# A change to a kernel

A Trainium2 kernel in raw Bass. Each change is traced through the code before it is run; then its result is given, and at the end why.

## The inputs

From the reference program:

~~~python
kernel_name = 'mk_conv_attn_hybrid_d4_conv_nhwc128_r4_fb3479'
~~~

The reference program's inputs, by name, type and shape:

~~~text
x: float32 [4, 16, 16, 32]
L0_conv_w_qkv: float32 [32, 96]
L0_conv_b_qkv: float32 [96]
L0_conv_w_dw: float32 [96, 1, 3, 3]
L0_conv_b_dw: float32 [96]
L0_conv_pconv_off_w: float32 [4, 8, 8, 3, 3]
L0_conv_w_off: float32 [4, 18, 32]
L0_conv_b_off: float32 [4, 18]
L0_conv_pconv_mask_w: float32 [8, 8, 3, 3]
L0_conv_w_mask: float32 [9, 32]
L0_conv_b_mask: float32 [9]
L0_conv_w_proj: float32 [32, 32]
L0_conv_b_proj: float32 [32]
L1_conv_reduction_kernel: float32 [32, 4]
L1_conv_attention_kernel: float32 [4, 4]
L1_conv_conv_kernels: float32 [4, 3, 3, 32, 32]
L1_conv_bias: float32 [4, 32]
L1_conv_bn_scale: float32 [32]
L1_conv_bn_bias: float32 [32]
L1_conv_bn_mean: float32 [32]
L1_conv_bn_var: float32 [32]
L2_attn_Wq: float32 [32, 32]
L2_attn_Wk: float32 [32, 32]
L2_attn_Wv: float32 [32, 32]
L2_ffn_router_w: float32 [32, 8]
L2_ffn_router_b: float32 [8]
L2_ffn_expert_w: float32 [8, 32, 32]
L2_ffn_expert_b: float32 [8, 32]
L3_attn_mask: bool [4, 1024]
L3_attn_wq_w: float32 [512, 32]
L3_attn_wq_b: float32 [512]
L3_attn_wk_w: float32 [512, 32]
L3_attn_wk_b: float32 [512]
L3_attn_wv_w: float32 [512, 32]
L3_attn_wv_b: float32 [512]
L3_attn_dense_w: float32 [32, 512]
L3_attn_dense_b: float32 [32]
L3_ffn_sigma: float32 [16]
L3_ffn_phi: float32 [1024, 16]
L3_ffn_M_u: float32 [4, 3, 32, 32]
L3_ffn_M_phi_plus: float32 [4, 16, 32, 32]
L3_ffn_M_phi_minus: float32 [4, 16, 32, 32]
L3_ffn_log_weights: float32 [4]
L3_ffn_gumbel: float32 [4]
~~~

## The kernel

This version passes the check below. Parts that the changes do not touch are left out, as marked.

~~~python
from contextlib import ExitStack
import concourse.bass as bass
from concourse import mybir
F32 = mybir.dt.float32
BF16 = mybir.dt.bfloat16
ALU = mybir.AluOpType
ACT = mybir.ActivationFunctionType
AX = mybir.AxisListType
P = 128
B, H, W, C = 4, 16, 16, 32
N = H * W
NH = N // P
T = B * NH
# ... lines 14 to 20 left out
NHEAD, D = 16, 32
HG = NHEAD * D // P
NF = 16
KU = 3
NSC = 4
STU = 2 * NF * D + KU * D
# ... lines 27 to 29 left out
BANK = 512
CST = (("ident", P), ("bmask", B), ("base", NH * 2 * J), ("boff", NOFF), ("pidx", 2), ("cs", 2 * NH),
# ... lines 32 to 34 left out
FRONT = (("wqkv", 3 * P), ("wdw", 27), ("bqkv", 3), ("bdw", 3), ("select", P), ("bmask8", B))
# ... lines 36 to 41 left out
XT = P + 1
LAGS = P + XT
PARITY = 2 * 3 * (P // 2)
TURN = (("cs_out", N), ("expand", NHEAD * D))
NPART = 3 * NHEAD
def width(block):
    return sum(n for _, n in block)
def columns(tensor, block):
    out, at = {}, 0
# ... lines 51 to 54 left out
class Steps:
    def __init__(self, semaphore, names):
        self.sem, self.names, self.said = semaphore, names.split(), 0
        assert len(set(self.names)) == len(self.names)
    def __getitem__(self, name):
        return self.names.index(name) + 1
    def step(self, name):
        assert self.names[self.said] == name, (self.names[self.said], name)
        self.said += 1
        return 1
def hybrid(nc, x_ch, cst_d, front_d, pw_d, l1_d, attk_d, l2_d, moe_d, moeb_d, l3w_d, l3b_d, l3_d, turn_d, sigma_d, stu_d, toep_d, parity_d, out, DBG=()):
    with ExitStack() as ctx:
        def sb(name, shape, dt=F32):
            return ctx.enter_context(nc.sbuf_tensor(name, shape, dt))
        def sem(name):
            return ctx.enter_context(nc.semaphore(name))
# ... lines 71 to 90 left out
        c, f, p1, p2, p3 = columns(cst, CST), columns(front, FRONT), columns(l1, L1), columns(l2, L2), columns(l3, L3)
        ident = c["ident"]
        identb = sb("identb", [P, P], BF16)
# ... lines 94 to 97 left out
        var_eps = sb("var_eps", [P, T])
        rstd = sb("rstd", [P, T])
# ... lines 100 to 115 left out
        arena = sb("arena", [P, 15296])
# ... lines 117 to 138 left out
        lsum = sb("lsum", [P, T])
        lneg = sb("lneg", [P, T])
        lvar = sb("lvar", [P, T])
        ln = sb("ln", [P, T * C])
# ... lines 143 to 168 left out
        ar_v, toep = arena[:, 8192:8192 + KU * N], arena[:, 8960:8960 + NF * LAGS + XT]
        att_ch, y1, x2, ctx_n, qc, kc, vt, ln_ch, x4d, x5p = (
# ... lines 171 to 182 left out
        turns = columns(late[:, 3072:3072 + width(TURN)], TURN)
# ... lines 184 to 187 left out
        den_ch, oc = late[0:32, 6912:6912 + T * P], late[0:2 * D, 7936:7936 + T * P]
# ... lines 189 to 192 left out
        parity = late3[:, 2608:2608 + PARITY]
        x3t, x4t, x5t, x6t = (late3[:, 1024 + i * N:1024 + (i + 1) * N] for i in range(4))
        lcen, lsq = comp[:, 0:T * C], comp[:, T * C:2 * T * C]
# ... lines 196 to 198 left out
        parts, stack1, stack2 = indexb[:, 0:1024], indexb[:, 1024:2048], indexb[:, 2048:3072]
        wmix_bd, rgt = late2[:, 2816:2816 + K2 * P], late2[:, 3968:3968 + T * E * E]
        ps = ctx.enter_context(nc.psum_tensor("ps", [P, 8, BANK], F32))
        d_x, d_cst, d_front, d_pw, d_l1, d_l2, d_moe, d_l3, d_stu, d_toep, d_parity, d_late, d_out = (
            sem("loaded_" + n) for n in ("x", "cst", "front", "pw", "l1", "l2", "moe", "l3", "stu", "toep", "parity", "late", "out"))
        v0 = Steps(sem("vector_front"), "identb neg1 pos1 base stats moments eps xg comp0 comp1 "
                   + " ".join(f"q{t}" for t in range(K2)) + " s20 s21 s30 s31 "
                   + " ".join(f"k{t} v{t}" for t in range(K2))
                   + " pos gate clamp near0 near1 near index rest0 rest1 rest2 rest3 low0 low1 low2 low3"
                   + " away hat0a hat0 gate1 sigmoid maskx hatm w4")
        a0 = Steps(sem("scalar_front"), "q k v s00 s01 s10 s11 qtok high0 high1 high2 high3 mid0 mid1 mid2 mid3"
                   " sigexp hat1a hat1")
        t0 = Steps(sem("tensor_front"), "comp q k v select offsets qtok table0 table1 table2 table3")
# ... lines 212 to 218 stand in the diff
        s_gp = sem("samples_in_psum")
        s_ge = sem("samples_copied")
        s_un = sem("unit_gathered")
        s_pk = sem("keys_product")
        s_pv = sem("values_product")
        s_px = sem("attention_exp")
        def unit_steps(u):
# ... lines 226 to 235 left out
        v1 = Steps(sem("vector_units"), " ".join(n for u in range(T + 3) for n in unit_steps(u)) + " inv att")
        t2 = Steps(sem("tensor_conv"), "attT proj poolred katt conv x2T")
        a2 = Steps(sem("scalar_conv"), "attT poolred kexp y1")
        v2 = Steps(sem("vector_conv"), "x1 stats moments eps xpad pool poolbd kmax kneg kinv katt mix0 mix1 mix2 mix3"
                   " mixbd0 mixbd1 mixbd2 bmix bsum binv bcent bshift x2 x2t")
        LN = "sum cen sq var eps ln "
        STACK = "ph pr pl s1b s2b "
        v3 = Steps(sem("vector_attn"), LN + "kc score0 " + " ".join(f"score{b + 1} first{b} second{b} neg{b}" for b in range(B - 1))
                   + f" first{B - 1} second{B - 1} neg{B - 1} sinv pt1 pt3 ctx x3")
        a3 = Steps(sem("scalar_attn"), "lnT qc vt " + " ".join(f"exp{b} exp{B + b}" for b in range(B)) + " pt0 pt2")
        t3 = Steps(sem("tensor_attn"), "lnT qc kc vt score0 score1 score2 score3 pt0 pt1 pt2 pt3 pv")
        v4 = Steps(sem("vector_moe"), LN + STACK + "rlog rgt req reqlt rsum rank rmax rsub chosen esel esum einv gated y ynorm x4")
        a4 = Steps(sem("scalar_moe"), "pm pd s1a s2a experts rexp")
        t4 = Steps(sem("tensor_moe"), "st0 st1 experts")
        v5 = Steps(sem("vector_linear"), LN + "cs0 cs1 " + STACK
# ... lines 251 to 270 stand in the diff
        q_mid = q_flat[:, W + 1:W + 1 + N]
        q_st = q_stack.rearrange("p (s y x) -> p s y x", s=2, y=H)
        xp = x1_pad[:].rearrange("p (y x) -> p y x", y=HP)
        kvv = kv[:].rearrange("p (j n) -> p j n", j=2)
        tabv = table[:].rearrange("p (q r s k d) -> p q r s k d", q=2, r=3, s=B * G, k=4)
        ohv = onehot[:].rearrange("p (u q j n) -> p u q j n", u=2, q=2, j=J)
        ixb = indexb[:].rearrange("p (u j n) -> p u j n", u=2, j=J)
        gv = gath.rearrange("p (r s d) -> p r s d", r=2, s=NH * J)
        tok = lambda ap: ap.rearrange("p (t c) -> p t c", t=T)
        tokhb = lambda ap: ap.rearrange("p (h b c) -> p h b c", b=B, h=NH)
        vcv = vcs.rearrange("p (t g n) -> p t g n", t=T, g=HG)
        fqv = fq.rearrange("p (g h b n) -> p g h b n", g=HG, h=NH, b=B)
        mcv = mcs.rearrange("p (g b s e) -> p g b s e", g=HG, b=B, s=2)
# ... lines 284 to 289 stand in the diff
        arv = ar_v.rearrange("p (i t e) -> p i t e", i=KU, t=T)
        AR_BANK = 4
        SELECTED = ((2, 0, NF * D), (3, NF * D, NF * D), (AR_BANK, 2 * NF * D, KU * D))
        WB = (0, 1, 6, 7)
        BROWS = slice(2 * C, 2 * C + 3)
        GRP = NH * J // 8
        def rep(ap, n):
            return ap.unsqueeze(len(ap.shape)).broadcast_to(list(ap.shape) + [n])
# ... lines 298 to 313 left out
        def shifted_queries(copy, r, s):
            tap = AROUND[4 * s + r]
            dy, dx = tap // 3 - 1, tap % 3 - 1
            rows, at = slice(r * C, (r + 1) * C), (dy + 1) * W + dx + 1
            cols = slice(max(0, -dx), W - max(0, dx))
# ... lines 319 to 332 left out
        def _(sp):
# ... lines 334 to 348 left out
            sp.dma_start(parity, parity_d).then_inc(d_parity, 16)
            sp.wait_ge(t5.sem, t5["kv3"])
            sp.dma_start(toep, toep_d).then_inc(d_toep, 16)
            sp.wait_ge(v6.sem, v6["x6"])
# ... lines 353 to 355 left out
        def _(pool_e):
            nc.gpsimd.memset(qkv_pad[:], 0.0).then_inc(g0.sem, g0.step("qkvpad"))
            nc.gpsimd.memset(q_flat[:], 0.0).then_inc(g0.sem, g0.step("qpad"))
            nc.gpsimd.memset(q_stack, 0.0).then_inc(g0.sem, g0.step("stackpad"))
            nc.gpsimd.memset(kv[:], 0.0).then_inc(g0.sem, g0.step("kvpad"))
            nc.gpsimd.memset(x1_pad[:], 0.0).then_inc(g0.sem, g0.step("xpad"))
            def power(out_ap, in_ap, exponent, name):
                nc.gpsimd.tensor_tensor(out=out_ap, in0=in_ap, in1=exponent, op=ALU.pow).then_inc(g0.sem, g0.step(name))
            pool_e.wait_ge(d_cst, 16)
            pool_e.wait_ge(v0.sem, v0["eps"])
            power(rstd[:, 0:1], var_eps[:, 0:1], c["neghalf"][:, 0:1], "rstd0")
            pool_e.wait_ge(d_l1, 32)
            nc.gpsimd.tensor_scalar(bn_var_eps[:], p1["bnvar"], 1e-5, None, ALU.add).then_inc(g0.sem, g0.step("bnvar"))
            pool_e.wait_ge(g0.sem, g0["bnvar"])
            power(bn_inv[:], bn_var_eps[:], c["neghalf"][:, 0:1], "bninv")
            pool_e.wait_ge(d_stu, 32)
            power(sig4[:], stu_sig[:], c["quarter"], "sigma")
            pool_e.wait_ge(v0.sem, v0["w4"])
            pool_e.wait_ge(a0.sem, a0["hat1"])
            for u in range(max(POOL_K, POOL_V + 1)):
                if u < POOL_K:
                    pool_e.wait_ge(s_ge, groups(u))
                    if u:
                        pool_e.wait_ge(v1.sem, v1[f"dots{u - 1}"])
                    keys_product(nc.gpsimd, u).then_inc(s_pk, 1)
                if 1 <= u <= POOL_V:
                    pool_e.wait_ge(v1.sem, v1[f"w4p{u - 1}"])
                    values_product(nc.gpsimd, u - 1).then_inc(s_pv, 1)
            def minus(out_ap, in_ap, part, name, after):
                steps, before = after
                pool_e.wait_ge(steps.sem, steps[before])
                nc.gpsimd.tensor_tensor(out=out_ap, in0=in_ap, in1=part, op=ALU.subtract).then_inc(gw.sem, gw.step(name))
            LROWS = slice(3 * C, P)
            pool_e.wait_ge(v2.sem, v2["eps"])
            power(rstd[:, 0:1], var_eps[:, 0:1], c["neghalf"][:, 0:1], "rstd1")
            pool_e.wait_ge(aw.sem, aw["mhi"])
            minus(moe[:], moe[:], moe_w1[:], "mres", (g0, "rstd1"))
            pool_e.wait_ge(aw.sem, aw["mbh"])
            minus(moeb[BROWS, :], moeb[BROWS, :], bias_hi("m"), "mbres", (gw, "mres"))
            pool_e.wait_ge(aw.sem, aw["lhi"])
            minus(l3w[:], l3w[:], w1, "lres", (gw, "mbres"))
            pool_e.wait_ge(aw.sem, aw["lbh"])
            minus(l3b[BROWS, :], l3b[BROWS, :], bias_hi("l"), "lbres", (gw, "lres"))
            pool_e.wait_ge(aw.sem, aw["mmid"])
            minus(moe_w1[LROWS, :], moe[LROWS, :], moe_w2[LROWS, :], "mlow", (gw, "lbres"))
            pool_e.wait_ge(aw.sem, aw["mbm"])
            minus(moe_w2[BROWS, :], moeb[BROWS, :], bias_mid("m"), "mblow", (gw, "mlow"))
            pool_e.wait_ge(aw.sem, aw["lmid"])
# ... lines 404 to 412 stand in the diff
                    mk = msel[:, 0:2 * NF * D].rearrange("p (m k e) -> p m k e", m=2, k=NF)
                    nc.gpsimd.tensor_tensor(out=mk, in0=mk, in1=rep(sig4[:].unsqueeze(1).broadcast_to([P, 2, NF]), D),
                                            op=ALU.mult).then_inc(g0.sem, g0.step("sm"))
                    pool_e.wait_ge(t3.sem, t3["pv"])
                    pool_e.wait_ge(g0.sem, g0["sm"])
                    nc.gpsimd.memset(stack2[BROWS, :], 1.0).then_inc(g0.sem, g0.step("ones"))
                if v is v4:
                    pool_e.wait_ge(a4.sem, a4["experts"])
                    pool_e.wait_ge(v4.sem, v4["esel"])
                    nc.gpsimd.tensor_tensor(out=tce(gated[:, NV * E * C:]),
                                            in0=experts.rearrange("p (t e c) -> p t c e", e=E, c=C),
                                            in1=chosen[:].rearrange("p (t e) -> p t e", e=E)[:, NV:].unsqueeze(2)
                                            .broadcast_to([P, T - NV, C, E]), op=ALU.mult).then_inc(g0.sem, g0.step("gated"))
                    pool_e.wait_ge(aw.sem, aw["shi"])
                    minus(msel[:], msel[:], stu_w1, "sres", (g0, "gated"))
# ... lines 428 to 433 stand in the diff
            def copy(out_ap, in_ap, steps, name, scale=1.0):
                nc.scalar.activation(out_ap, in_ap, ACT.Copy, scale=scale).then_inc(steps.sem, steps.step(name))
            act.wait_ge(g0.sem, g0["qkvpad"])
            act.wait_ge(d_front, 16)
            for j, (name, src) in enumerate((("q", ps[:, 0, 0:N]), ("k", ps[:, 0, N:2 * N]), ("v", ps[:, 1, 0:N]))):
                if j == 0:
                    act.wait_ge(t0.sem, t0["v"])
                nc.scalar.activation(qkvp[:, j, 1:1 + H, 1:1 + W], img(src), ACT.Identity, bias=f["bqkv"][:, j:j + 1])\
                    .then_inc(a0.sem, a0.step(name))
            act.wait_ge(g0.sem, g0["stackpad"])
# ... lines 444 to 475 left out
            def unit_exp(u):
                act.wait_ge(v1.sem, v1[f"peak{u}"])
                at = (u % NH * B + u // NH) * G
# ... lines 479 to 486 left out
            nc.scalar.activation(hat1, away, ACT.Abs, bias=neg1[:]).then_inc(a0.sem, a0.step("hat1a"))
            act.wait_ge(a0.sem, a0["hat1a"])
            nc.scalar.activation(hats.rearrange("p (n z) -> p n z", z=2)[:, :, 1], hat1, ACT.Relu,
                                 bias=pos1[:], scale=-1.0).then_inc(a0.sem, a0.step("hat1"))
# ... lines 491 to 513 left out
            for r, bank in enumerate(WB):
                at = lambda ap: ap.rearrange("p (g r e) -> p g r e", g=HG, r=4)[:, :, r, :]
# ... lines 516 to 545 left out
            for n, w in (("m", moe_w2[:]), ("l", w2)):
                act.wait_ge(gw.sem, gw[n + "blow"])
                two = slice(2 * C, 2 * C + 2)
# ... lines 549 to 559 left out
            pr = prob.rearrange("p (b k) -> p b k", b=B)
            for b, h in ((b, h) for b in range(B) for h in range(NH)):
                t = h * B + b
                if h == 0:
                    act.wait_ge(v3.sem, v3[f"neg{b}"])
# ... lines 565 to 570 left out
            def stacked(v, a, t, bias=True):
                act.wait_ge(v.sem, v["pr"])
                copy(partv[:, :, 1, :], tok(lsq), a, "pm")
                copy(partv[:, :, 3, :], partv[:, :, 0, :], a, "pd")
                act.wait_ge(t.sem, t["st0"])
                copy(stack1[:, 0:BANK], psb[0][:, 0:BANK], a, "s1a")
                if bias:
                    copy(stack2[0:2 * C, 0:BANK], psb[0][0:2 * C, 0:BANK], a, "s2a")
            stacked(v4, a4, t4)
            act.wait_ge(v4.sem, v4["rlog"])
            copy(experts.rearrange("p (t n) -> p t n", t=T - NV), ps[:, NV:, 0:E * C], a4, "experts")
            act.wait_ge(v4.sem, v4["rsub"])
            nc.scalar.activation(rexp[:], rexp[:], ACT.Exp).then_inc(a4.sem, a4.step("rexp"))
            act.wait_ge(g0.sem, g0["sm"])
# ... lines 585 to 587 left out
            for t in range(T):
                h = t // B
                act.wait_ge(t5.sem, t5[f"k{t}"])
                nc.scalar.activation(fk[:, t * BANK:(t + 1) * BANK], ps[:, 2 * t % 8, :], ACT.Exp, bias=neg1[:])\
                    .then_inc(a5.sem, a5.step(f"ek{t}"))
                act.wait_ge(t5.sem, t5[f"v{t}"])
                copy(vcv[:, t, :, 0:P], ps[:, (2 * t + 1) % 8, :].rearrange("p (g n) -> p g n", g=HG), a5, f"vc{t}",
                     c["cs"][:, 2 * h:2 * h + 1])
            def act_copy(out_ap, in_ap):
                return nc.scalar.activation(out_ap, in_ap, ACT.Copy)
            for i in range(8):
                act.wait_ge(t5.sem, t5[f"q{i}"])
                nc.scalar.activation(fq[:, i * BANK:(i + 1) * BANK], ps[:, i % 4, :], ACT.Exp, bias=neg1[:])\
                    .then_inc(a5.sem, a5.step(f"eq{i}"))
                if i in (1, 5):
                    act.wait_ge(t5.sem, t5[f"kv{i // 2}"])
                    keys_sums(act_copy, i // 2)
                    heads_products(act_copy, i // 2).then_inc(a5.sem, a5.step(f"kv{i // 2}"))
            act.wait_ge(gw.sem, gw["sres"])
            copy(stu_w2, msel[:], aw, "smid")
            for half in range(2):
                act.wait_ge(t5.sem, t5[f"den{half}"])
                copy(den_ch[:, half * BANK:(half + 1) * BANK], ps[0:32, half, :], a5, f"dc{half}")
# ... lines 611 to 624 stand in the diff
            def layernorm(src, v, pool_step):
                X = tok(src)
                nv.reduce_sum(lsum[:], X, axis=AX.X).then_inc(v.sem, v.step("sum"))
                dve.wait_ge(v.sem, v["sum"])
                nv.scalar_tensor_tensor(out=tok(lcen), in0=rep(lsum[:], C), scalar=-1.0 / C, in1=X,
                                        op0=ALU.mult, op1=ALU.add).then_inc(v.sem, v.step("cen"))
                dve.wait_ge(v.sem, v["cen"])
                nv.tensor_tensor(out=lsq, in0=lcen, in1=lcen, op=ALU.mult).then_inc(v.sem, v.step("sq"))
                dve.wait_ge(v.sem, v["sq"])
                nv.reduce_sum(lvar[:], tok(lsq), axis=AX.X).then_inc(v.sem, v.step("var"))
                dve.wait_ge(v.sem, v["var"])
                nv.tensor_scalar(var_eps[:], lvar[:], 1.0 / C, 1e-5, ALU.mult, ALU.add).then_inc(v.sem, v.step("eps"))
                dve.wait_ge(g0.sem, g0[pool_step])
                nv.tensor_tensor(out=tok(ln[:]), in0=tok(lcen), in1=rep(rstd[:], C), op=ALU.mult)\
                    .then_inc(v.sem, v.step("ln"))
            def stacked(v, a, t, bias=True):
                dve.wait_ge(v.sem, v["ln"])
                nv.tensor_copy(partv[:, :, 0, :], tok(ln[:])).then_inc(v.sem, v.step("ph"))
                dve.wait_ge(v.sem, v["ph"])
                nv.tensor_tensor(out=tok(lsq), in0=tok(ln[:]), in1=partv[:, :, 0, :], op=ALU.subtract)\
                    .then_inc(v.sem, v.step("pr"))
                dve.wait_ge(a.sem, a["pm"])
                nv.tensor_tensor(out=partv[:, :, 2, :], in0=tok(lsq), in1=partv[:, :, 1, :], op=ALU.subtract)\
                    .then_inc(v.sem, v.step("pl"))
                dve.wait_ge(t.sem, t["st1"])
                nv.tensor_copy(stack1[:, BANK:], psb[1][:, 0:BANK]).then_inc(v.sem, v.step("s1b"))
                if bias:
                    nv.tensor_copy(stack2[0:2 * C, BANK:], psb[1][0:2 * C, 0:BANK]).then_inc(v.sem, v.step("s2b"))
            def moments_of(src, v):
# ... lines 654 to 657 left out
                nv.tensor_scalar(var_eps[:, 0:1], moments[:, 1:2], 1e-5, None, ALU.add).then_inc(v.sem, v.step("eps"))
            dve.wait_ge(d_cst, 16)
            nv.tensor_copy(identb[:], ident).then_inc(v0.sem, v0.step("identb"))
# ... lines 661 to 668 left out
            dve.wait_ge(g0.sem, g0["rstd0"])
# ... lines 670 to 891 left out
            for i in range(3):
                taps = slice(3 * i, 3 * i + 3)
# ... lines 894 to 939 left out
            dve.wait_ge(t3.sem, t3["pv"])
# ... lines 941 to 964 left out
            nv.reduce_max(rmax[:], te(rlog[:]), axis=AX.X).then_inc(v4.sem, v4.step("rmax"))
            dve.wait_ge(v4.sem, v4["rmax"])
            nv.tensor_tensor(out=te(rexp[:]), in0=te(rlog[:]), in1=rep(rmax[:], E), op=ALU.subtract)\
                .then_inc(v4.sem, v4.step("rsub"))
            nv.tensor_scalar(chosen[:], rank[:], 2.0, None, ALU.is_lt).then_inc(v4.sem, v4.step("chosen"))
            dve.wait_ge(v4.sem, v4["chosen"])
            dve.wait_ge(a4.sem, a4["rexp"])
            nv.tensor_tensor(out=chosen[:], in0=chosen[:], in1=rexp[:], op=ALU.mult).then_inc(v4.sem, v4.step("esel"))
            dve.wait_ge(v4.sem, v4["esel"])
            nv.reduce_sum(rsum[:], te(chosen[:]), axis=AX.X).then_inc(v4.sem, v4.step("esum"))
            dve.wait_ge(v4.sem, v4["esum"])
            nv.reciprocal(rsum[:], rsum[:]).then_inc(v4.sem, v4.step("einv"))
            dve.wait_ge(v4.sem, v4["einv"])
            nv.tensor_tensor(out=tce(gated[:, 0:NV * E * C]),
                             in0=ps[:, 0:NV, 0:E * C].rearrange("p t (e c) -> p t c e", e=E),
                             in1=te(chosen[:])[:, 0:NV].unsqueeze(2).broadcast_to([P, NV, C, E]), op=ALU.mult)\
                .then_inc(v4.sem, v4.step("gated"))
            dve.wait_ge(g0.sem, g0["gated"])
            dve.wait_ge(v4.sem, v4["gated"])
            nv.reduce_sum(lsq, gated.rearrange("p (n e) -> p n e", e=E), axis=AX.X).then_inc(v4.sem, v4.step("y"))
            dve.wait_ge(v4.sem, v4["y"])
            nv.tensor_tensor(out=tok(lsq), in0=tok(lsq), in1=rep(rsum[:], C), op=ALU.mult)\
                .then_inc(v4.sem, v4.step("ynorm"))
            dve.wait_ge(v4.sem, v4["ynorm"])
            nv.tensor_tensor(out=x4t, in0=x3t, in1=lsq, op=ALU.add).then_inc(v4.sem, v4.step("x4"))
            dve.wait_ge(v4.sem, v4["x4"])
# ... lines 991 to 996 left out
            for t in range(T):
# ... lines 998 to 1003 left out
                nv.tensor_scalar(vcv[:, t, :, P:2 * P], ps[:, (2 * t + 1) % 8, :].rearrange("p (g n) -> p g n", g=HG),
                                 c["cs"][:, 2 * h + 1:2 * h + 2], None, ALU.mult).then_inc(v5.sem, v5.step(f"vs{t}"))
            for i in range(8):
                blk = slice(i * BANK, (i + 1) * BANK)
# ... lines 1008 to 1010 left out
                if i in (3, 7):
                    dve.wait_ge(t5.sem, t5[f"kv{i // 2}"])
                    keys_sums(nv.tensor_copy, i // 2).then_inc(v5.sem, v5.step(f"ks{i // 2}"))
                if i == 3:
                    heads_products(nv.tensor_copy, 1).then_inc(v5.sem, v5.step("kv1"))
            dve.wait_ge(v5.sem, v5["ks3"])
            dve.wait_ge(a5.sem, a5["kv2"])
            nv.tensor_tensor(out=ks_bd.rearrange("p (g n h) -> p g n h", g=HG, h=NHEAD),
                             in0=rep(ks_sb[:].rearrange("p (g n) -> p g n", g=HG), NHEAD),
# ... lines 1020 to 1026 stand in the diff
                dn = dv.rearrange("p (b h) n -> p b h n", h=NH)
                dp = den_p[:, half * 4 * NPART:(half + 1) * 4 * NPART].rearrange("p (t r n) -> p t r n", t=4, r=3)
                dt = ps[:, DB[half], 0:4 * 2 * NHEAD].rearrange("p (b h s n) -> p b h s n", b=2, h=NH, s=2)
                dve.wait_ge(t5.sem, t5[f"denT{half}"])
                for h in range(NH):
                    nv.tensor_scalar(dn[:, :, h, :], dt[:, :, h, 0, :], c["cs"][:, 2 * h:2 * h + 1], 1e-5, ALU.mult, ALU.add)\
                        .then_inc(v5.sem, v5.step(f"cos{half}{h}"))
                for h in range(NH):
                    dve.wait_ge(v5.sem, v5[f"cos{half}{h}"])
                    nv.scalar_tensor_tensor(out=dn[:, :, h, :], in0=dt[:, :, h, 1, :], scalar=c["cs"][:, 2 * h + 1:2 * h + 2],
                                            in1=dn[:, :, h, :], op0=ALU.mult, op1=ALU.add)\
# ... lines 1038 to 1041 left out
                for part, name, less in ((0, f"dh{half}", f"dr{half}"), (1, f"dm{half}", f"ds{half}")):
                    nv.tensor_copy(dp[:, :, part, :], dv).then_inc(v5.sem, v5.step(name))
                    dve.wait_ge(v5.sem, v5[name])
                    nv.tensor_tensor(out=dv, in0=dv, in1=dp[:, :, part, :], op=ALU.subtract).then_inc(v5.sem, v5.step(less))
                    dve.wait_ge(v5.sem, v5[less])
                nv.tensor_copy(dp[:, :, 2, :], dv).then_inc(v5.sem, v5.step(f"dl{half}"))
            for i in range(8):
                half, hg = i // HG, i % HG
                q = fqv[:, hg, :, 2 * half:2 * half + 2, :].rearrange("p h b n -> p b h n")
# ... lines 1051 to 1076 stand in the diff
                nv.scalar_tensor_tensor(out=x6t[:, cols], in0=ps[:, 4, cols], scalar=window[:, parity_of:parity_of + 1],
                                        in1=x5p[:, cols], op0=ALU.mult, op1=ALU.add)\
                    .then_inc(v6.sem, v6.step(("x6a", "x6")[parity_of]))
        @block.tensor
        def _(pe):
            def mm(out_ap, lhsT, rhs, start=True, stop=True):
                return nc.tensor.matmul(out_ap, lhsT, rhs, start=start, stop=stop)
            pe.wait_ge(d_pw, 16)
            for i in range(3):
                ins = mm(ps[:, 6, i * NOFF:(i + 1) * NOFF], pw[:, i * P:(i + 1) * P], pw[:, 3 * P:])
# ... lines 1087 to 1089 left out
            for j, (name, dst) in enumerate((("q", ps[:, 0, 0:N]), ("k", ps[:, 0, N:2 * N]), ("v", ps[:, 1, 0:N]))):
                mm(dst, f["wqkv"][:, j * P:(j + 1) * P], xg[:]).then_inc(t0.sem, t0.step(name))
            pe.wait_ge(v0.sem, v0["q8"])
            mm(ps[:, 7, 0:N + 2 * (W + 1)], f["select"], q_flat[:]).then_inc(t0.sem, t0.step("select"))
            pe.wait_ge(a0.sem, a0["s11"])
            pe.wait_ge(v0.sem, v0["s31"])
            for h in range(NH):
                hs = slice(h * P, (h + 1) * P)
# ... lines 1098 to 1105 left out
            for i in range(4):
                if i == 2:
                    pe.wait_ge(v0.sem, v0["gate"])
                for k in range(4):
                    at = (i // 2) * P + (k // 2) * W + k % 2
# ... lines 1111 to 1189 left out
            pe.wait_ge(v3.sem, v3["ln"])
# ... lines 1191 to 1208 left out
            def turned(b):
                pe.wait_ge(a3.sem, a3[f"exp{B + b}"])
                for r in range(3):
                    ins = nc.tensor.transpose(ps[:, b, r * P:(r + 1) * P], prob[:, (b * 3 + r) * P:(b * 3 + r + 1) * P],
                                              ident)
                ins.then_inc(t3.sem, t3.step(f"pt{b}"))
# ... lines 1215 to 1227 left out
            ins.then_inc(t3.sem, t3.step("pv"))
            def stacked(v, a, t, bias=True, tiles=range(T)):
                pe.wait_ge(v.sem, v["pl"])
                pe.wait_ge(a.sem, a["pd"])
                for i, tile in enumerate(tiles):
                    ins = nc.tensor.transpose(psb[i // 4][:, i % 4 * P:(i % 4 + 1) * P],
                                              parts[:, tile * P:(tile + 1) * P], identb[:])
                    if i % 4 == 3:
                        ins.then_inc(t.sem, t.step(f"st{i // 4}"))
                pe.wait_ge(a.sem, a["s2a" if bias else "s1a"])
                pe.wait_ge(v.sem, v["s2b" if bias else "s1b"])
# ... lines 1239 to 1244 left out
            pe.wait_ge(g0.sem, g0["ones"])
# ... lines 1246 to 1262 left out
            for hg in range(HG):
# ... lines 1264 to 1283 left out
                ins.then_inc(t5.sem, t5.step(f"kv{hg}"))
            pe.wait_ge(v5.sem, v5["ksb"])
            def to_tokens(half):
# ... lines 1287 to 1289 left out
                for i in range(4):
                    at = (4 * half + i) * P
                    ins = nc.tensor.transpose(ps[:, DB[half], i * 32:(i + 1) * 32], den_ch[:, at:at + P], ident[0:32, 0:32])
                ins.then_inc(t5.sem, t5.step(f"denT{half}"))
            def to_rows(half):
# ... lines 1295 to 1300 left out
                ins.then_inc(t5.sem, t5.step(f"dp{half}"))
            for b in range(B):
# ... lines 1303 to 1307 left out
                if b % 2:
                    ins.then_inc(t5.sem, t5.step(f"den{b // 2}"))
# ... lines 1310 to 1312 left out
            def expand(i):
# ... lines 1314 to 1316 left out
                if i >= len(EB):
                    pe.wait_ge(v5.sem, v5[f"qn{i - len(EB)}"])
                mm(ps[:, EB[i % len(EB)], :], expandb[0:NPART, hg * P:(hg + 1) * P],
                   den_parts[0:NPART, half * BANK:(half + 1) * BANK]).then_inc(t5.sem, t5.step(f"ex{i}"))
            def output(i):
                half, hg = i // HG, i % HG
                pe.wait_ge(v5.sem, v5[f"qn{i}"])
                if i == 0:
                    pe.wait_ge(v5.sem, v5["kv3"])
                for b in (2 * half, 2 * half + 1):
                    n = hg * B + b
                    ins = mm(ps[0:2 * D, 1 + half, b % 2 * N:(b % 2 + 1) * N], mcs[:, n * 2 * D:(n + 1) * 2 * D],
                             fqv[:, hg, :, b, :], start=hg == 0 and b % 2 == 0, stop=hg == HG - 1 and b % 2 == 1)
                if hg == HG - 1:
                    ins.then_inc(t5.sem, t5.step(f"out{half}"))
            for i in range(HG):
                expand(i)
            to_rows(1)
            output(0)
            for i in range(HG, 2 * HG):
# ... lines 1337 to 1373 stand in the diff
            pe.wait_ge(d_toep, 16)
            pe.wait_ge(a6.sem, a6["vp5"])
            pe.wait_ge(v6.sem, v6["vm5"])
            for k in range(NF):
                at = k * LAGS
                add(ODD, toep[:, at + P + 1:at + LAGS], v_diff[:, k * N:k * N + P], start=k == 0)
            pe.wait_ge(a6.sem, a6["ar0"])
            pe.wait_ge(v6.sem, v6["ar1"])
            for k in range(NF):
                at = k * LAGS
                add(EVEN, toep[:, at + P:at + LAGS - 1], v_diff[:, k * N + P:(k + 1) * N])
                add(BOTH, toep[:, at:at + P], v_sum[:, k * N:(k + 1) * N])
            at, taps = NF * LAGS, [ar_v[:, i * N:(i + 1) * N] for i in range(KU)]
            shift = toep[:, at:at + P]
            add(BOTH, ident, taps[0])
            add(ODD, ident, taps[1][:, EVEN])
            add(EVEN, shift, taps[1][:, ODD])
            ins = add(BOTH, shift, taps[2], stop=True)
            ins.then_inc(t6.sem, t6.step("out"))
def kernel(**inputs):
# ... lines 1394 to 1488 left out
    parity = np.zeros((P, 2, 3, P // 2), f32)
    for r in range(2):
        parity[:, r, 1] = p[:, None] == 2 * np.arange(P // 2)[None, :] + r
    parity = parity.reshape(P, -1)
# ... lines 1493 to 1506 left out
~~~

## The check

Each version is built for the chip and then run in the instruction-level simulator with its race detector on. The run must end, and the outputs must be finite and agree with the reference within bounds. A version can fail by a data race, a semaphore race, a deadlock, NaN or inf, wrong values, a read of memory that it has not written, or a refusal by the build. The simulator fills memory that was never written with NaN and refuses most reads of bytes that still belong to an earlier tile.

## Change 1, to the kernel above

~~~diff
--- before.py
+++ after.py
@@ -212,7 +212,7 @@
         g0 = Steps(sem("pool_steps"), "qkvpad qpad stackpad kvpad xpad rstd0 bnvar bninv sigma "
                    + ""
                    + " rstd1 rstd2 sm ones rstd3 gated rstd4 "
-                   "rstd5")
+                   "rstd50 rstd51")
         s_bc = sem("index_spread")
         s_bce = sem("index_copied")
         s_oh = sem("onehot_ready")
@@ -251,20 +251,21 @@
                    + " ".join(f"fk{t} vs{t}" for t in range(T)) + " fq0 fq1 fq2 fq3 ks1 kv1 fq4 fq5 fq6 fq7 ks3 ksb kv3 bias"
                    + " "
                    + " ".join(f"cos{i}0 cos{i}1 den{i}0 den{i}1 inv{i} dh{i} dr{i} dm{i} ds{i} dl{i}" for i in range(2)) + " "
-                   + " ".join(f"qn{i}" for i in range(8)) + " oc0 oc1 x5")
+                   + " ".join(f"qn{i}" for i in range(8)) + " oc0 x50 oc1 x51")
         a5 = Steps(sem("scalar_linear"), "pm pd s1a s2a expand " + " ".join(f"ek{t} vc{t}" for t in range(T))
                    + " eq0 eq1 kv0 eq2 eq3 eq4 eq5 kv2 eq6 eq7 dc0 dc1 dp0 dp1")
         t5 = Steps(sem("tensor_linear"), "st0 st1 " + " ".join(f"k{t} v{t}" for t in range(T))
                    + " q0 q1 kv0 q2 q3 kv1 q4 q5 kv2 q6 q7 kv3 den0 denT0 den1 denT1 dp0 "
-                   + "ex0 ex1 ex2 ex3 dp1 ex4 ex5 ex6 out0 ex7 out1 fold")
+                   + "ex0 ex1 ex2 ex3 dp1 ex4 ex5 ex6 out0 ex7 fold0 out1 fold1")
         tw = Steps(sem("tensor_weights"), "wd sel")
         aw = Steps(sem("scalar_weights"), "mhi sel0 sel1 sel2 mbh wdw0 wdb0 wdw1 wdb1 wdw2 wdb2 wdw3 wdb3 lhi lb1 lbh mmid mbm lmid lbm mw2m mw2h lw2m lw2h shi smid")
         gw = Steps(sem("pool_weights"), "mres mbres lres lbres mlow mblow llow lblow sres slow")
         vz = Steps(sem("vector_select"), "z zmax zneg zinv soft zgt zeq zeqlt zadd rank hard diff w lenp length win wrow wcol wpick nwpick")
         az = Steps(sem("scalar_select"), "exp")
-        v6 = Steps(sem("vector_stu"), LN + "ph pr pl s1b " + " ".join(f"vm{t}" for t in range(T)) + " ar1 x6a x6")
-        a6 = Steps(sem("scalar_stu"), "x5p pm pd s1a " + " ".join(f"vp{t}" for t in range(T)) + " ar0")
-        t6 = Steps(sem("tensor_stu"), "x5p st0 st1 " + " ".join(f"v{t}" for t in range(T)) + " out")
+        v6 = Steps(sem("vector_stu"), "sum0 cen0 sq0 var0 eps0 ln0 ph0 pr0 sum1 cen1 pl0 sq1 var1 eps1 ln1 ph1 pr1 pl1 s1b "
+                   + " ".join(f"vm{t}" for t in range(T)) + " ar1 x5p1 x6a x6")
+        a6 = Steps(sem("scalar_stu"), "pm0 pd0 s1a pm1 pd1 vp0 vp1 vp2 vp3 ar0 x5p0 vp4 vp5 vp6 vp7")
+        t6 = Steps(sem("tensor_stu"), "st0 v0 v1 st1 " + " ".join(f"v{t}" for t in range(2, T)) + " out")
         block = ctx.enter_context(nc.Block())
         img = lambda ap: ap.rearrange("p (y x) -> p y x", y=H)
         qkvp = qkv_pad[:].rearrange("p (j y x) -> p j y x", j=3, y=HP)
@@ -284,6 +285,13 @@
         partv = parts.rearrange("p (t r c) -> p t r c", t=T, r=4)
         NV = T - 3
         tce = lambda ap: ap.rearrange("p (t c e) -> p t c e", e=E, c=C)
+        def half_of(ap, q):
+            return ap.rearrange("p (q n) -> p q n", q=2)[:, q, :]
+        def small(q):
+            return ps[:, 6 + q, 0:KU * BANK // 4], ps[:, 6 + q, KU * BANK // 4:]
+        TILES = [(r * B + b, r, b) for q in range(2) for r in range(2) for b in (2 * q, 2 * q + 1)]
+        arp = ar_v.rearrange("p (i r q n) -> p i r q n", i=KU, r=2, q=2)
+        x5pv = x5p.rearrange("p (r q n) -> p r q n", r=2, q=2)
         DB = (2, 7)
         EB = (3, 4, 5, 6, 7, 0)
         psb = [ps[:, i, :].bitcast(BF16) for i in range(2)]
@@ -404,9 +412,9 @@
             minus(w1[LROWS, :], l3w[LROWS, :], w2[LROWS, :], "llow", (gw, "mblow"))
             pool_e.wait_ge(aw.sem, aw["lbm"])
             minus(w2[BROWS, :], l3b[BROWS, :], bias_mid("l"), "lblow", (gw, "llow"))
-            for i, v in enumerate((v3, v4, v5, v6)):
+            for i, v in enumerate((v3, v4, v5)):
                 pool_e.wait_ge(v.sem, v["eps"])
-                pool_e.wait_ge(*((gw.sem, gw["lblow"]), (g0.sem, g0["ones"]), (gw.sem, gw["sres"]), (gw.sem, gw["slow"]))[i])
+                pool_e.wait_ge(*((gw.sem, gw["lblow"]), (g0.sem, g0["ones"]), (gw.sem, gw["sres"]))[i])
                 power(rstd[:], var_eps[:], c["neghalf"], f"rstd{i + 2}")
                 if v is v3:
                     pool_e.wait_ge(aw.sem, aw["sel2"])
@@ -428,6 +436,11 @@
                 if v is v5:
                     pool_e.wait_ge(aw.sem, aw["smid"])
                     minus(stu_w1[LROWS, :], msel[LROWS, :], stu_w2[LROWS, :], "slow", (g0, "rstd4"))
+            for half in range(2):
+                cols = slice(half * T // 2, (half + 1) * T // 2)
+                pool_e.wait_ge(v6.sem, v6[f"eps{half}"])
+                pool_e.wait_ge(*((gw.sem, gw["slow"]), (g0.sem, g0["rstd50"]))[half])
+                power(rstd[:, cols], var_eps[:, cols], c["neghalf"][:, cols], f"rstd5{half}")
         @block.scalar
         def _(act):
             act.dma_start(cst[:], cst_d).then_inc(d_cst, 16)
@@ -611,14 +624,23 @@
             for half in range(2):
                 act.wait_ge(t5.sem, t5[f"dp{half}"])
                 copy(den_parts[0:NPART, half * BANK:(half + 1) * BANK], psb[0][0:NPART, 0:BANK], a5, f"dp{half}")
-            act.wait_ge(t6.sem, t6["x5p"])
-            copy(x5p, ps[:, 5, 0:N], a6, "x5p")
-            stacked(v6, a6, t6, bias=False)
-            for t in range(T):
-                act.wait_ge(t6.sem, t6[f"v{t}"])
+            def middle(q):
+                pv = half_of(parts, q).rearrange("p (t r c) -> p t r c", r=4, c=C)
+                act.wait_ge(v6.sem, v6[f"pr{q}"])
+                copy(pv[:, :, 1, :], half_of(lsq, q).rearrange("p (t c) -> p t c", c=C), a6, f"pm{q}")
+                copy(pv[:, :, 3, :], pv[:, :, 0, :], a6, f"pd{q}")
+            middle(0)
+            act.wait_ge(t6.sem, t6["st0"])
+            copy(stack1[:, 0:BANK], ps[:, 6, :].bitcast(BF16)[:, 0:BANK], a6, "s1a")
+            middle(1)
+            for i, (t, _, _) in enumerate(TILES):
+                act.wait_ge(t6.sem, t6[f"v{i}"])
                 copy(v_sum.rearrange("p (k t e) -> p k t e", k=NF, t=T)[:, :, t, :],
-                     ps[:, 2 * (t % 3), :].rearrange("p (k e) -> p k e", k=NF), a6, f"vp{t}")
-            copy(arv[:, :, 0:B, :], ps[:, 6, 0:B * KU * D].rearrange("p (b i e) -> p i b e", b=B, i=KU), a6, "ar0")
+                     ps[:, 2 * (i % 3), :].rearrange("p (k e) -> p k e", k=NF), a6, f"vp{i}")
+                if i == 3:
+                    taps, by_parity = small(0)
+                    copy(arp[:, :, :, 0, :], taps.rearrange("p (i r n) -> p i r n", i=KU, r=2), a6, "ar0")
+                    copy(x5pv[:, :, 0, :], by_parity.rearrange("p (r n) -> p r n", r=2), a6, "x5p0")
         @block.vector
         def _(dve):
             nv = nc.vector
@@ -1020,7 +1042,8 @@
                              in1=c["headsel"].rearrange("p (g h) -> p g h", g=HG).unsqueeze(2)
                              .broadcast_to([P, HG, 2 * B, NHEAD]), op=ALU.mult).then_inc(v5.sem, v5.step("ksb"))
             heads_products(nv.tensor_copy, 3).then_inc(v5.sem, v5.step("kv3"))
-            nv.tensor_tensor(out=tok(x4d), in0=tok(x4t), in1=p3["denseb"].unsqueeze(1).broadcast_to([P, T, D]),
+            nv.tensor_tensor(out=x4d.rearrange("p (b h c) -> p h b c", b=B, h=NH), in0=tokhb(x4t),
+                             in1=p3["denseb"].unsqueeze(1).unsqueeze(1).broadcast_to([P, NH, B, D]),
                              op=ALU.add).then_inc(v5.sem, v5.step("bias"))
             for half in range(2):
                 dv = den[:, half * 4 * NHEAD:(half + 1) * 4 * NHEAD].rearrange("p (t n) -> p t n", t=4)
@@ -1051,26 +1074,70 @@
                 dve.wait_ge(t5.sem, t5[f"ex{i}"])
                 nv.tensor_tensor(out=q, in0=q, in1=ps[:, EB[i % len(EB)], :].rearrange("p (b h n) -> p b h n", b=2, h=NH),
                                  op=ALU.mult).then_inc(v5.sem, v5.step(f"qn{i}"))
-            halves = [slice(i * BANK, (i + 1) * BANK) for i in range(2)]
+            def turned(q):
+                dve.wait_ge(t5.sem, t5[f"out{q}"])
+                nv.tensor_tensor(out=oc[:, q * BANK:(q + 1) * BANK].rearrange("p (b n) -> p b n", b=2),
+                                 in0=ps[0:2 * D, 1 + q, :].rearrange("p (b n) -> p b n", b=2),
+                                 in1=turns["cs_out"][0:2 * D, :].unsqueeze(1).broadcast_to([2 * D, 2, N]), op=ALU.mult)\
+                    .then_inc(v5.sem, v5.step(f"oc{q}"))
+            def centred(q):
+                xq, cen = half_of(x5t, q), half_of(lcen, q)
+                dve.wait_ge(t5.sem, t5[f"fold{q}"])
+                nv.tensor_tensor(out=xq, in0=half_of(x4d, q), in1=ps[:, (0, 3)[q], 0:P], op=ALU.add)\
+                    .then_inc(v5.sem, v5.step(f"x5{q}"))
+                dve.wait_ge(v5.sem, v5[f"x5{q}"])
+                nv.reduce_sum(half_of(lsum[:], q), tiles4(xq), axis=AX.X).then_inc(v6.sem, v6.step(f"sum{q}"))
+                dve.wait_ge(v6.sem, v6[f"sum{q}"])
+                nv.scalar_tensor_tensor(out=tiles4(cen), in0=rep(half_of(lsum[:], q), C), scalar=-1.0 / C, in1=tiles4(xq),
+                                        op0=ALU.mult, op1=ALU.add).then_inc(v6.sem, v6.step(f"cen{q}"))
+            def variance(q):
+                cen, sq = half_of(lcen, q), half_of(lsq, q)
+                dve.wait_ge(v6.sem, v6[f"cen{q}"])
+                nv.tensor_tensor(out=sq, in0=cen, in1=cen, op=ALU.mult).then_inc(v6.sem, v6.step(f"sq{q}"))
+                dve.wait_ge(v6.sem, v6[f"sq{q}"])
+                nv.reduce_sum(half_of(lvar[:], q), tiles4(sq), axis=AX.X).then_inc(v6.sem, v6.step(f"var{q}"))
+                dve.wait_ge(v6.sem, v6[f"var{q}"])
+                nv.tensor_scalar(half_of(var_eps[:], q), half_of(lvar[:], q), 1.0 / C, 1e-5, ALU.mult, ALU.add)\
+                    .then_inc(v6.sem, v6.step(f"eps{q}"))
+            def parts_of(q):
+                return half_of(parts, q).rearrange("p (t r c) -> p t r c", r=4, c=C)
+            def normalised(q):
+                lnq = tiles4(half_of(ln[:], q))
+                dve.wait_ge(g0.sem, g0[f"rstd5{q}"])
+                nv.tensor_tensor(out=lnq, in0=tiles4(half_of(lcen, q)), in1=rep(half_of(rstd[:], q), C), op=ALU.mult)\
+                    .then_inc(v6.sem, v6.step(f"ln{q}"))
+                dve.wait_ge(v6.sem, v6[f"ln{q}"])
+                nv.tensor_copy(parts_of(q)[:, :, 0, :], lnq).then_inc(v6.sem, v6.step(f"ph{q}"))
+                dve.wait_ge(v6.sem, v6[f"ph{q}"])
+                nv.tensor_tensor(out=tiles4(half_of(lsq, q)), in0=lnq, in1=parts_of(q)[:, :, 0, :], op=ALU.subtract)\
+                    .then_inc(v6.sem, v6.step(f"pr{q}"))
+            def low(q):
+                dve.wait_ge(a6.sem, a6[f"pm{q}"])
+                nv.tensor_tensor(out=parts_of(q)[:, :, 2, :], in0=tiles4(half_of(lsq, q)), in1=parts_of(q)[:, :, 1, :],
+                                 op=ALU.subtract).then_inc(v6.sem, v6.step(f"pl{q}"))
+            tiles4 = lambda ap: ap.rearrange("p (t c) -> p t c", c=C)
             dve.wait_ge(d_late, 32)
-            for i, hs in enumerate(halves):
-                dve.wait_ge(t5.sem, t5[f"out{i}"])
-                nv.tensor_tensor(out=oc[:, hs].rearrange("p (b n) -> p b n", b=2),
-                                 in0=ps[0:2 * D, 1 + i, :].rearrange("p (b n) -> p b n", b=2),
-                                 in1=turns["cs_out"][0:2 * D, :].unsqueeze(1).broadcast_to([2 * D, 2, N]), op=ALU.mult)\
-                    .then_inc(v5.sem, v5.step(f"oc{i}"))
-            dve.wait_ge(t5.sem, t5["fold"])
-            nv.tensor_tensor(out=x5t, in0=x4d, in1=ps[:, 0, 0:N], op=ALU.add).then_inc(v5.sem, v5.step("x5"))
-            dve.wait_ge(v5.sem, v5["x5"])
-            layernorm(x5t, v6, "rstd5")
-            stacked(v6, a6, t6, bias=False)
-            for t in range(T):
-                dve.wait_ge(t6.sem, t6[f"v{t}"])
+            turned(0)
+            centred(0)
+            variance(0)
+            turned(1)
+            normalised(0)
+            centred(1)
+            low(0)
+            variance(1)
+            normalised(1)
+            low(1)
+            dve.wait_ge(t6.sem, t6["st1"])
+            nv.tensor_copy(stack1[:, BANK:], ps[:, 7, :].bitcast(BF16)[:, 0:BANK]).then_inc(v6.sem, v6.step("s1b"))
+            for i, (t, _, _) in enumerate(TILES):
+                dve.wait_ge(t6.sem, t6[f"v{i}"])
                 nv.tensor_copy(v_diff.rearrange("p (k t e) -> p k t e", k=NF, t=T)[:, :, t, :],
-                               ps[:, 2 * (t % 3) + 1, :].rearrange("p (k e) -> p k e", k=NF))\
-                    .then_inc(v6.sem, v6.step(f"vm{t}"))
-            nv.tensor_copy(arv[:, :, B:, :], ps[:, 7, 0:B * KU * D].rearrange("p (b i e) -> p i b e", b=B, i=KU))\
-                .then_inc(v6.sem, v6.step("ar1"))
+                               ps[:, 2 * (i % 3) + 1, :].rearrange("p (k e) -> p k e", k=NF))\
+                    .then_inc(v6.sem, v6.step(f"vm{i}"))
+            taps, by_parity = small(1)
+            nv.tensor_copy(arp[:, :, :, 1, :], taps.rearrange("p (i r n) -> p i r n", i=KU, r=2)).then_inc(v6.sem, v6.step("ar1"))
+            nv.tensor_copy(x5pv[:, :, 1, :], by_parity.rearrange("p (r n) -> p r n", r=2)).then_inc(v6.sem, v6.step("x5p1"))
+            dve.wait_ge(v6.sem, v6["x5p1"])
             dve.wait_ge(t6.sem, t6["out"])
             for parity_of in range(2):
                 cols = slice(parity_of * B * D, (parity_of + 1) * B * D)
@@ -1337,37 +1404,53 @@
                 expand(i)
                 if i < 2 * HG - 1:
                     output(i - HG + 1)
+            def fold(q):
+                pe.wait_ge(v5.sem, v5[f"oc{q}"])
+                for i in range(4):
+                    at = (4 * q + i) * P
+                    ins = mm(ps[:, (0, 3)[q], i * D:(i + 1) * D], oc[:, at:at + P], c["fold"][0:2 * D, :])
+                ins.then_inc(t5.sem, t5.step(f"fold{q}"))
+            def by_parity(q):
+                xq = half_of(x5t, q).rearrange("p (b h c) -> p b h c", b=2, h=NH)
+                pe.wait_ge(v5.sem, v5[f"x5{q}"])
+                for r in range(2):
+                    for h in range(NH):
+                        at = r * (PARITY // 2) + (1 - h) * (P // 2)
+                        mm(small(q)[1][:, r * P // 2:(r + 1) * P // 2], parity[:, at:at + P], xq[:, :, h, :],
+                           start=h == 0, stop=h == 1)
+            def stack_half(q):
+                pe.wait_ge(v6.sem, v6[f"pl{q}"])
+                pe.wait_ge(a6.sem, a6[f"pd{q}"])
+                for i in range(4):
+                    t = 4 * q + i
+                    ins = nc.tensor.transpose(ps[:, 6 + q, :].bitcast(BF16)[:, i * P:(i + 1) * P],
+                                              parts[:, t * P:(t + 1) * P], identb[:])
+                ins.then_inc(t6.sem, t6.step(f"st{q}"))
             for i in range(HG, 2 * HG):
                 output(i)
-            for b in range(B):
-                if b % 2 == 0:
-                    pe.wait_ge(v5.sem, v5[f"oc{b // 2}"])
-                for h in range(NH):
-                    ins = mm(ps[:, 0, (h * B + b) * D:(h * B + b + 1) * D], oc[:, (b * NH + h) * P:(b * NH + h + 1) * P],
-                             c["fold"][0:2 * D, :])
-            ins.then_inc(t5.sem, t5.step("fold"))
-            pe.wait_ge(v5.sem, v5["x5"])
+                if i == 2 * HG - 2:
+                    fold(0)
             pe.wait_ge(d_parity, 16)
-            for r in range(2):
-                for h in range(NH):
-                    at = r * (PARITY // 2) + (1 - h) * (P // 2)
-                    ins = mm(ps[:, 5, r * P:(r + 1) * P], parity[:, at:at + P], x5t[:, h * P:(h + 1) * P],
-                             start=r == 0 and h == 0, stop=r == 1 and h == 1)
-            ins.then_inc(t6.sem, t6.step("x5p"))
-            stacked(v6, a6, t6, bias=False, tiles=[h * B + b for b in range(B) for h in range(NH)])
+            by_parity(0)
+            fold(1)
+            by_parity(1)
+            stack_half(0)
+            pe.wait_ge(a6.sem, a6["s1a"])
             pe.wait_ge(gw.sem, gw["slow"])
-            tokens = stack1.rearrange("p (b i r) -> p b r i", b=B, r=2)
-            for t in range(T):
-                r, b, two = t // B, t % B, 2 * C
-                if t == 2:
-                    pe.wait_ge(a6.sem, a6["x5p"])
-                if t >= 3:
-                    pe.wait_ge(a6.sem, a6[f"vp{t - 3}"])
-                    pe.wait_ge(v6.sem, v6[f"vm{t - 3}"])
-                for out_ap, w in ((ps[:, 6 + t // B, t % B * KU * D:(t % B + 1) * KU * D], slice(2 * NF * D, STU)),
-                                  (ps[:, 2 * (t % 3), :], slice(0, NF * D)), (ps[:, 2 * (t % 3) + 1, :], slice(NF * D, 2 * NF * D))):
+            tokens, two = stack1.rearrange("p (b i r) -> p b r i", b=B, r=2), 2 * C
+            for i, (_, r, b) in enumerate(TILES):
+                if i == 2:
+                    stack_half(1)
+                if i >= 3:
+                    pe.wait_ge(a6.sem, a6[f"vp{i - 3}"])
+                    pe.wait_ge(v6.sem, v6[f"vm{i - 3}"])
+                if i == 4:
+                    pe.wait_ge(v6.sem, v6["s1b"])
+                taps = small(b // 2)[0].rearrange("p (i t e) -> p i t e", i=KU, t=4)[:, :, i % 4, :]
+                for out_ap, w in ((taps, slice(2 * NF * D, STU)),
+                                  (ps[:, 2 * (i % 3), :], slice(0, NF * D)), (ps[:, 2 * (i % 3) + 1, :], slice(NF * D, 2 * NF * D))):
                     ins = two_passes(out_ap, (tokens[:, b, r, :], stu_w1[:, w]), (tokens[0:two, b, r, :], stu_w2[0:two, w]))
-                ins.then_inc(t6.sem, t6.step(f"v{t}"))
+                ins.then_inc(t6.sem, t6.step(f"v{i}"))
             EVEN, ODD, BOTH = slice(0, P), slice(P, 2 * P), slice(0, 2 * P)
             def add(to, lags, values, **kw):
                 return mm(ps[:, 4, to], lags, values, **{"start": False, "stop": False, **kw})
~~~

### Trace

1. The diff, hunk by hunk.
 - `g0`: `rstd5` becomes `rstd50 rstd51`.
 - Step lists: `v5` gains `x50`/`x51`, `t5` gains `fold0`/`fold1`, and `v6`, `a6` and `t6` are reordered.
 - Helpers: `half_of`, `small` (PSUM banks 6 and 7), `TILES`, `arp`, `x5pv`.
 - Pool: the `v6` trip leaves the loop, and two half-width `power` calls are added.
 - Scalar: `middle`, copies from bank 6, and the `vp` loop with `ar0` and `x5p0` placed at i == 3.
 - Vector: `x4d` in (b h c) order, two pipelined halves, `vm` loop, `ar1`, `x5p1`.
 - Tensor: `fold`, `by_parity`, `stack_half`, and a `TILES` loop. The final convolution that follows `add` is not edited.

2. Step orders against the lists.
 - Vector issues x50, sum0, cen0, sq0, var0, eps0, oc1, ln0, ph0, pr0, x51, sum1, cen1, pl0, sq1, var1, eps1, ln1, ph1, pr1, pl1, s1b. The `v6` and `v5` lists agree.
 - Tensor issues out0 in `output(3)`, ex7, then fold0 after `output(6)`, out1 and fold1. `t5` agrees. `t6` is st0, v0, v1, st1, v2 to v7, out, which agrees.
 - Scalar issues pm0, pd0, s1a, pm1, pd1, vp0 to vp3, ar0, x5p0, vp4 to vp7. The assert in `step` is satisfied.

3. Does the new order deadlock? `fold(0)` waits `oc0`, which needs qn7 and out0; ex7 and `output(3)` are already issued by then. `by_parity(0)` waits x50, which needs fold0. `fold(1)` waits oc1, which needs out1, issued just before. `stack_half(0)` needs pl0 and pd0. These need rstd50, which needs eps0 and `slow`. `stack_half(1)` at i == 2 needs pl1, which needs pm1, and ACT reaches `middle(1)` after st0. DVE then waits st1 before vm0, and tensor waits vp0/vm0 only at i = 3, after st1. No cycle appears.

4. Layout. `fold` puts tile 4q+i = b*NH+h in columns i*32, so x5 is in (b h c) order, and `x4d` is now written through `p (b h c) -> p h b c` from `tokhb(x4t)`. The orders match. Tiles 4q..4q+3 transpose into stack columns 512q onward, so `tokens` sees b = 0, 1 in the first half. `taps` is (i, t of 4, e) with t = 2r + b%2, and `arp` splits `ar_v` as (i r q n) with n = 64, so each value lands at t = r*B + b. `x5pv` gives (r, b, c) likewise.

5. Do banks 6 and 7 collide? Four bf16 transposes fill 512 two-byte slots, fp32 columns 0:256; `by_parity` holds 384:512. Its group for r = 0 is finished before r = 1 starts. The Trainium skill's PSUM page says that `first_mm` clears written-bits over the bank, not data, so the later starts in bank 6 leave the finished parity columns readable. Tensor waits `s1a` before the first taps go into bank 6. At i = 4 it waits `s1b` before taps go into bank 7. ACT reads bank 6 again only after v3 (i == 3), and tiles 4 to 7 put their taps in bank 7. DVE reads bank 7 after v7. No overlap between engines.

6. Banks 0 to 5. `fold(0)` takes bank 0, last used by ex5 and read by qn5, which precedes oc0 on `v5`. `fold(1)` takes bank 3, read by qn6. In the `TILES` loop i = 0 uses banks 0 and 1 (readers x50, oc0), i = 1 uses banks 2 and 3 (oc1, x51), i = 2 uses banks 4 and 5. x51 was awaited in `by_parity(1)`. From i = 3, `vp{i-3}` and `vm{i-3}` guard the reuse. Closed.

7. Halves on Vector and Pool. `rstd[:, 0:4]` and `[:, 4:8]` are disjoint, as are the halves of `var_eps`, `lcen` and `lsq`. `low(q)` waits `pm{q}`, and ACT issued that after waiting `pr{q}`, so the DVE read of `lsq` is ordered. Whether `comp` or `x5t` shares bytes with something `output(7)` still reads is in lines left out.

8. `TILES` by hand: i = 0..7 gives t = 0, 1, 4, 5, 2, 3, 6, 7. The convolution begins with `pe.wait_ge(a6.sem, a6["vp5"])` and `v6["vm5"]`, then reads `v_diff[:, k * N:k * N + P]`, which is t = 0..3. The last of those is i = 5, so vm5 covers it. Writing bank 4 needs ACT's read at i = 5, and vp5 covers that too.

9. The second wait is `pe.wait_ge(a6.sem, a6["ar0"])` with `pe.wait_ge(v6.sem, v6["ar1"])`, followed by `add(EVEN, ..., v_diff[:, k * N + P:(k + 1) * N])` and `add(BOTH, ..., v_sum[:, k * N:(k + 1) * N])`. Do these still cover all the writes? `ar1` is a DVE step after vm7, so `v_diff` is complete. For `a6`, the old list was `x5p pm pd s1a`, vp0 to vp7, `ar0`: ar0 was value 13, above vp7 at 12. The new values are pm0 1, pd0 2, s1a 3, pm1 4, pd1 5, vp0..vp3 6..9, ar0 10, x5p0 11, vp4 12, vp5 13, vp6 14, vp7 15. The wait for `ar0` now asks for 10, and the stronger preceding one asks for 13.

10. Is vp6 or vp7 ordered some other way? vp6 writes `v_sum` at t = 6, columns k*256+192 to k*256+223, and vp7 writes t = 7, columns k*256+224 to k*256+255. `BOTH` at k = 0 reads columns 0 to 255. Tensor's waits inside the `TILES` loop end at vp4 (i = 7). `ar1` is raised by DVE after waiting only `t6["v7"]`, vm7 being its own; DVE waits on no `a6` step after pm1. ACT starts vp7 on the same `t6["v7"]`, so DVE and ACT run side by side. No printed wait reaches 14 or 15 before the `v_sum` matmul. The engines are independent and synchronise only through semaphores, by the Trainium skill's architecture page, so the two accesses are unordered.

11. The remaining `x5p` read: x5p0 has value 11, below the 13 that tensor awaits before `out`, and DVE awaits `out` and x5p1. `ar_v` half 0 is value 10, also covered. These two are ordered.

12. Weighing: step orders, layouts, banks and the deadlock question all close on printed lines. The uncovered access is PE reading `v_sum` at t = 6 and 7 while ACT may still be writing it. The lack of order holds on every schedule, whatever the timing, so a race detector should report it. If the reads did come early, wrong values would be a consequence of the same fault. The forecast is a data race on `v_sum`.

Verdict before the run: it fails with a data race (chance of passing: 4 in 100).

### Result

The version failed with a data race.

~~~text
RaceCondition: Single-core race (core 0)
READ(arena) without proper synchronization with prior op WRITE(arena) which is Activation instruction #267, but this READ is only synchronized with Activation instructions through #266.
Prior Instruction I-665 : ACT Activation wait:S[tensor_stu]>=9 out=[dt.float32@arena_set+192:[[15296, 128], [256, 16], [1, 32]]] in=[dt.float32@ps_set:[[4096, 128], [1, 512]], 0, 1, 0] func=ActivationFunctionType.Copy  update:S[scalar_stu]++1
Current Instruction I-3985 :  PE Matmult out=[dt.float32@ps_set+2048:[[4096, 128], [1, 256]]] in=[dt.float32@arena_set:[[15296, 128], [1, 256]], dt.float32@arena_set+8960:[[15296, 128], [1, 128]]] start_tensor_calc=False stop_tensor_calc=False tile_size=(128, 128) tile_position=(0, 0) 
~~~

## Trying a fix

Step 10 found it. Activation #267 waits `tensor_stu` 9, which is `v6`, so it is the vp6 write at arena+192; the PE read of arena columns 0 to 255 is ordered only through #266, vp5. The second wait must name the last `v_sum` copy, `vp7`.

~~~diff
--- before.py
+++ after.py
@@ -1461,5 +1461,5 @@
                 at = k * LAGS
                 add(ODD, toep[:, at + P + 1:at + LAGS], v_diff[:, k * N:k * N + P], start=k == 0)
-            pe.wait_ge(a6.sem, a6["ar0"])
+            pe.wait_ge(a6.sem, a6["vp7"])
             pe.wait_ge(v6.sem, v6["ar1"])
             for k in range(NF):
~~~

The wait now asks `scalar_stu` for 15, after all eight `v_sum` copies, `ar0` and `x5p0`; `ar1` already covers `v_diff`. ACT needs only `v7` to reach 15, and Tensor has issued that, so no deadlock arises. What remains is a later fault hidden by the stop, in the tap adds or in the final `x6` steps; their printed waits cover `ar_v` and `x5p`, so this weighs little. Chance of passing: 94 in 100.

The patched version passed the check.

The run confirms that waiting for `vp7` removes the reported race and that no later fault shows in the simulator; the patched version was not run on a chip. The patch cures the fault and keeps all of change 1. The k = 0 `add(EVEN, ...)` reads only `v_diff`, yet it also waits for the last `v_sum` copies, as it did before the change. No other printed wait needs the same mending.

## Why change 1 failed

The deciding rule is the Trainium skill's architecture page: engines run in parallel and synchronise only through semaphores. Before the change `ar0` was the last step of the `a6` list, so the wait on it also covered every `v_sum` copy. By that page, a chip could read stale `v_sum` too (not run).

The trace in hindsight. The forecast was right, in the kind of fault and in the place. Steps 9 and 10 decided it, and they hold. Step 7 left open whether `comp` or `x5t` shares bytes with other data, for lack of printed lines. The patched version changes only this wait and passes the check, so the simulator reports no race there either.

To carry over. When a change reorders a semaphore's step list, recount every untouched wait on its steps and check which reads and writes that the wait covered before now come after its value.
